# A change to a kernel

A Trainium2 kernel in raw Bass. Each change is traced through the code before it is run; then its result is given, and at the end why.

## The inputs

From the reference program:

~~~python
kernel_name = 'mk_lm_tower_d2_tok_ids1024_r4_b787ae'
~~~

The reference program's inputs, by name, type and shape:

~~~text
x: int32 [16, 128]
mask_BS_i1_0: int32 [16, 128]
itok_BS_0_511: int32 [16, 128]
L0_tok_word_emb: float32 [30522, 256]
L0_tok_pos_emb: float32 [128, 256]
L0_tok_type_emb: float32 [2, 256]
L0_tok_ln_gamma: float32 [256]
L0_tok_ln_beta: float32 [256]
L0_attn_Wq: float32 [256, 256]
L0_attn_bq: float32 [256]
L0_attn_Wk: float32 [256, 256]
L0_attn_bk: float32 [256]
L0_attn_Wv: float32 [256, 256]
L0_attn_bv: float32 [256]
L0_attn_Wo: float32 [256, 256]
L0_attn_bo: float32 [256]
L0_attn_Wfc: float32 [256, 256]
L0_attn_bfc: float32 [256]
L0_attn_proj: float32 [44, 16]
L0_ffn_prototypes: float32 [32, 256]
L0_ffn_B: float32 [32, 16, 256]
L0_ffn_A: float32 [32, 256, 16]
L0_ffn_bias: float32 [32, 256]
L0_ffn_temp: float32 []
L1_attn_Wq: float32 [256, 256]
L1_attn_Wk: float32 [256, 256]
L1_attn_Wv: float32 [256, 256]
L1_attn_Wo: float32 [256, 256]
L1_ffn_W1: float32 [1024, 256]
L1_ffn_b1: float32 [1024]
L1_ffn_W2: float32 [256, 1024]
L1_ffn_b2: float32 [256]
~~~

## The kernel

This version passes the check below. Parts that the changes do not touch are left out, as marked.

~~~python
from contextlib import ExitStack
import numpy as np
import concourse.bass as bass
from concourse import mybir
ALU = mybir.AluOpType
ACT = mybir.ActivationFunctionType
F32 = mybir.dt.float32
F16 = mybir.dt.float16
BF16 = mybir.dt.bfloat16
I32 = mybir.dt.int32
U32 = mybir.dt.uint32
AX_X = mybir.AxisListType.X
P = 128
D = 256
KC = D // P
TILES = 16
H = 16
DH = D // H
M = 44
HP = H // 2
MP = 2 * M
VA = DH + 1
PROTO = 32
RANK = 16
R2 = PROTO * RANK
F1 = 1024
FC = F1 // P
VOCAB, POS, TYPES = 30522, 128, 2
FEATURE_EPS = 1e-4
EMB_EPS, LN_EPS, QUANT_EPS = 1e-12, 1e-5, 1e-5
HIDDEN_SCORE = -1e30
SLOT = 64
PARTS = 3 * DH
KEYS = H * SLOT + DH
SPLIT_W = KEYS + H * SLOT
WS = 256.0
SKEW = {"E": -1, "P": 0, "F": 1, "R": 2, "M": 3}
FIRST_STEP, LAST_STEP = -1, TILES - 1 + SKEW["M"]
LOOP_FROM, LOOP_TO = SKEW["M"] + 1, TILES - 2
class Step:
    def __init__(self, i):
        self.i = i
        self.static = isinstance(i, int)
    def has(self, stage):
        return not self.static or 0 <= self.i - SKEW[stage] < TILES
    def tile(self, stage):
        return self.i - SKEW[stage]
    def before(self, stage):
        t = self.i - SKEW[stage]
        return min(max(t, 0), TILES) if self.static else t
    def after(self, stage):
        return self.before(stage) + (1 if self.has(stage) else 0)
    def next_gather(self):
        return not self.static or 0 <= self.i + 2 < TILES
def wait(eng, sem, count):
    if not (isinstance(count, int) and count <= 0):
        eng.wait_ge(sem, count)
def program(nc, A, out):
    with ExitStack() as ctx:
        def sb(name, shape, dt=F32):
            return ctx.enter_context(nc.sbuf_tensor(name, shape, dt))
        def sem(name):
            return ctx.enter_context(nc.semaphore(name))
        PS = ctx.enter_context(nc.psum_tensor("PS", [P, 8, 512], F32))
# ... lines 65 to 87 left out
        protoT = sb("protoT", [P, KC, PROTO])
        protoT2 = sb("protoT2", [P, KC, PROTO])
        proto_sq = sb("proto_sq", [P, KC, PROTO])
        p2 = sb("p2", [1, PROTO])
        fbT = sb("fbT", [P, KC, R2])
        faT = sb("faT", [P, R2 // P, D])
        fbias = sb("fbias", [PROTO, D])
        temp = sb("temp", [P, 4])
        iota_i = sb("iota_i", [P, PROTO], I32)
        iota = sb("iota", [P, PROTO])
        consts = sb("consts", [P, 4])
        halves = sb("halves", [P, PROTO])
        rope_cos = sb("rope_cos", [P, 2 * D])
        rope_sin = sb("rope_sin", [P, 2 * D])
        rwqk = sb("rwqk", [P, KC, 2 * D])
        rwv = sb("rwv", [P, KC, D])
        rwo = sb("rwo", [P, KC, D])
        mask_f = sb("mask_f", [P, 2, P])
        mask_qk = sb("mask_qk", [P, 4, P], BF16)
        mask_kq = sb("mask_kq", [P, 4, P], BF16)
        SPLITS = {"wqkT": (wqkT, 2 * D), "wvT": (wvT, D), "fbT": (fbT, R2), "protoT2": (protoT2, PROTO),
                  "rwqk": (rwqk, 2 * D), "rwv": (rwv, D)}
        whi = {k: sb(f"{k}_hi", [P, KC, n], F16) for k, (_, n) in SPLITS.items()}
        wlo = {k: sb(f"{k}_lo", [P, KC, n], F16) for k, (_, n) in SPLITS.items()}
        w1 = sb("w1", [P, KC * F1])
        w2 = sb("w2", [P, FC * D])
        wneg = sb("wneg", [P, F1])
        w1q = sb("w1q", [P, KC, F1], F16)
        w2q = sb("w2q", [P, FC, D])
        absum = sb("absum", [P, 2])
        thr = sb("thr", [P, 4])
        b1 = sb("b1", [P, FC])
        b2 = sb("b2", [P, D])
        hres = sb("hres", [P, TILES, D])
        def slots(o):
            return split[:, 0:2 * H * SLOT].rearrange("p (h s) -> p h s", s=SLOT)[:, :, o:o + DH]
        def h_of(t):
            return hres[:, bass.ds(t, 1), :].rearrange("p a n -> p (a n)")
# ... lines 126 to 130 left out
        LNS = ("E", "P", "F", "R", "M")
# ... lines 132 to 134 left out
        xn = {x: sb(f"xn{x}", [P, D]) for x in "PFRM"}
        xhi = {x: sb(f"xhi{x}", [P, KC, P], F16) for x in "PFRM"}
        xlo = {x: sb(f"xlo{x}", [P, KC, P], F16) for x in "PFRM"}
# ... lines 138 to 153 left out
        oden = sb("oden", [P, H])
        onorm = sb("onorm", [P, D])
        oT = sb("oT", [P, KC, P])
        ofb = sb("ofb", [P, D])
        xsq = sb("xsq", [P, D])
        x2 = sb("x2", [P, 1])
        d2 = sb("d2", [P, PROTO])
        dist = sb("dist", [P, PROTO])
        ndist = sb("ndist", [P, PROTO])
        top = sb("top", [P, 8])
        topi = sb("topi", [P, 8], U32)
        topf = sb("topf", [P, 2])
        gap = sb("gap", [P, 1])
        second = sb("second", [P, 1])
        wsum = sb("wsum", [P, 2])
# ... lines 169 to 178 left out
        rT = sb("rT", [P, 2 * H // 2, P], F16)
# ... lines 180 to 182 left out
        pfull = sb("pfull", [P, 4, 4, P])
        plo = sb("plo", [P, 4, 4, P], F16)
        rden = sb("rden", [P, H])
        rout = sb("rout", [P, D])
        roT = sb("roT", [P, KC, P])
        mh = sb("mh", [P, FC, P])
        hb = sb("hb", [P, D])
        outb = sb("outb", [P, D])
        ids_in = sem("ids_in"); load = {x: sem(f"weights_in_{x}") for x in "EPFRM"}
        proj_zero = sem("proj_zero"); proj_in = sem("proj_in")
        gathered = sem("gathered"); ids_ok = sem("ids_ok"); idx_ok = sem("idx_ok")
        g_const = sem("g_const"); v_const = sem("v_const"); s_const = sem("s_const")
        wof_ps = sem("wof_ps"); wof_ok = sem("wof_ok"); p2_ps = sem("p2_ps"); p2_ok = sem("p2_ok")
# ... lines 196 to 199 left out
        xT_ps = {x: sem(f"xT_ps_{x}") for x in "PFRM"}; xT_ok = {x: sem(f"xT_ok_{x}") for x in "PFRM"}
# ... lines 201 to 203 left out
        kb_ps = sem("kb_ps"); kb_ok = sem("kb_ok"); kd_ok = sem("kd_ok"); ke_ok = sem("ke_ok"); kp_ok = sem("kp_ok")
        ctx_ps = sem("ctx_ps"); ctx_ok = sem("ctx_ok")
        tdq_ps = sem("tdq_ps"); qb_ok = sem("qb_ok"); qd_ok = sem("qd_ok"); qe_ok = sem("qe_ok")
        qp_ps = sem("qp_ps"); qp_ok = sem("qp_ok")
        o_ps = sem("o_ps"); o_ok = sem("o_ok"); oT_ps = sem("oT_ps"); oT_ok = sem("oT_ok")
        of_ps = sem("of_ps"); hP_ok = sem("hP_ok")
        x2_ok = sem("x2_ok"); fh_ps = sem("fh_ps"); proto_ps = sem("proto_ps"); d2_ok = sem("d2_ok"); dist_ok = sem("dist_ok")
        gap_ok = sem("gap_ok"); second_ok = sem("second_ok"); gate_ok = sem("gate_ok"); hg_ok = sem("hg_ok")
        hgT_ps = sem("hgT_ps"); hgT_ok = sem("hgT_ok"); y_ps = sem("y_ps"); hF_ok = sem("hF_ok")
        rqk_ps = sem("rqk_ps"); rope_ok = sem("rope_ok"); rot_ok = sem("rot_ok")
        rv_ps = sem("rv_ps"); vhi_ok = sem("vhi_ok"); vlo_ok = sem("vlo_ok"); rT_ps = sem("rT_ps")
        rqT_ok = sem("rqT_ok"); rkT_ok = sem("rkT_ok"); rothi_ok = sem("rothi_ok"); rotlo_ok = sem("rotlo_ok")
        s1_ps = sem("s1_ps"); rmax_ok = sem("rmax_ok"); nmT_ps = sem("nmT_ps"); nmT_ok = sem("nmT_ok")
        s2_ps = sem("s2_ps"); phi_ok = sem("phi_ok"); plo_ok = sem("plo_ok"); pv_ps = sem("pv_ps"); ro_ok = sem("ro_ok")
        roT_ps = sem("roT_ps"); roT_ok = sem("roT_ok"); wo_ps = sem("wo_ps"); hR_ok = sem("hR_ok")
        xlo_ok = {x: sem(f"xlo_ok_{x}") for x in "PFRM"}; whi_ok = sem("whi_ok"); wlo_ok = sem("wlo_ok"); m_ps = sem("m_ps"); mh_ok = sem("mh_ok"); hb_ok = sem("hb_ok")
        y2_ps = sem("y2_ps"); out_ok = sem("out_ok"); stored = sem("stored")
        N_LOAD = {"E": 2, "P": 8, "F": 5, "R": 5, "M": 4}
        G_CONST, V_CONST = 14, 9
        block = ctx.enter_context(nc.Block())
        @block.sync
        def _(sp):
            def get(x, dst, src):
                sp.dma_start(dst, src).then_inc(load[x], 16)
# ... lines 228 to 260 left out
        def _(g):
            def held(sem_, count):
                wait(g, sem_, count)
                g.sem_inc(g_held, 1)
            tables = (A["word"], A["pos"], A["type"])
            def gather(t):
                held(idx_ok, t)
                g.tensor_copy(idx[:, :].unsqueeze(2), ids[:, :, bass.ds(t, 1)]).then_inc(idx_ok, 1)
                held(idx_ok, t + 1)
                for k in range(3):
                    g.indirect_dma_start(emb[:, k, :], None, tables[k],
                                         bass.IndirectOffsetOnAxis(idx[:, k:k + 1], 0)).then_inc(gathered, 16)
# ... lines 273 to 298 left out
            def ln_power(x, t, eps_col):
                wait(g, ln_v[x], 3 * t + 2)
                g.tensor_tensor(rstd[x][:, 0:1], mv[x][:, 1:2], consts[:, eps_col:eps_col + 1], ALU.add)\
                    .then_inc(ln_g[x], 1)
                wait(g, ln_g[x], 2 * t + 1)
                g.tensor_tensor(rstd[x][:, 1:2], rstd[x][:, 0:1], consts[:, 0:1], ALU.pow).then_inc(ln_g[x], 1)
            def step(s):
                if s.has("R"):
                    t = s.tile("R")
# ... lines 308 to 311 left out
                if s.has("E"):
                    t = s.tile("E")
                    wait(g, gathered, 48 * t + 48)
                    g.tensor_tensor(esum1[:, :], emb[:, 0, :], emb[:, 1, :], ALU.add).then_inc(e_sum, 1)
                    wait(g, e_sum, 2 * t + 1)
                    g.tensor_tensor(esum[:, :], esum1[:, :], emb[:, 2, :], ALU.add).then_inc(e_sum, 1)
                if s.has("R"):
                    t = s.tile("R")
                    wait(g, rothi_ok, 3 * t + 1)
                    g.tensor_tensor(slots(32), rot[:, :, :], slots(16), ALU.subtract).then_inc(rotlo_ok, 1)
                if s.has("M"):
                    t = s.tile("M")
                    if s.static and t == 0:
                        g.wait_ge(load["M"], 16 * N_LOAD["M"])
                    wait(g, hR_ok, t + 1)
                    wait(g, out_ok, t)
                    g.tensor_tensor(hb[:, :], h_of(t), b2[:, :], ALU.add).then_inc(hb_ok, 1)
                if s.has("F"):
                    t = s.tile("F")
                    wait(g, d2_ok, t + 1)
                    g.tensor_tensor(dist[:, :], d2[:, :], halves[:, :], ALU.pow).then_inc(dist_ok, 1)
                if s.has("E"):
                    t = s.tile("E")
                    ln_power("E", t, 1)
                    wait(g, ln_v["E"], 3 * t + 3)
                    g.tensor_tensor(escaled[:, :], ehat[:, :], gamma[:, :], ALU.mult).then_inc(e_out, 1)
                    wait(g, e_out, 2 * t + 1)
                    g.tensor_tensor(h_of(t), escaled[:, :], beta[:, :], ALU.add).then_inc(e_out, 1)
                    if s.next_gather():
                        gather(t + 1)
                    ln_power("P", t, 2)
                if s.has("F"):
                    ln_power("R", s.tile("F"), 2)
                if s.has("P"):
                    ln_power("F", s.tile("P"), 2)
                if s.has("R"):
                    ln_power("M", s.tile("R"), 2)
# ... lines 349 to 355 left out
        def _(v):
            def held(sem_, count):
                wait(v, sem_, count)
                v.sem_inc(v_held, 1)
            def bc(ap, shape):
                return ap.to_broadcast(shape)
            v.wait_ge(ids_in, 16)
            for k, n in enumerate((VOCAB, POS, TYPES)):
                v.tensor_scalar(ids_neg[:, k, :], ids[:, k, :], 0.0, float(n), ALU.is_lt, ALU.mult).then_inc(v_const, 1)
            for k in range(3):
                v.wait_ge(v_const, k + 1)
                v.tensor_tensor(ids[:, k, :], ids[:, k, :], ids_neg[:, k, :], ALU.add).then_inc(v_const, 1)
            for k, n in enumerate((VOCAB, POS, TYPES)):
                v.wait_ge(v_const, 4 + k)
                v.tensor_scalar(ids[:, k, :], ids[:, k, :], 0.0, float(n - 1), ALU.max, ALU.min).then_inc(ids_ok, 1)
            def norm_stats(x, t, src, sem_, count):
                held(sem_, count)
                v.bn_stats(stats[x][:, :], src).then_inc(ln_v[x], 1)
                held(ln_v[x], 3 * t + 1)
                v.bn_aggr(mv[x][:, :], stats[x][:, :]).then_inc(ln_v[x], 1)
            def norm_apply(x, t, src, dst):
                wait(v, ln_g[x], 2 * t + 2)
                v.tensor_scalar(dst, src, mv[x][:, 0:1], rstd[x][:, 1:2], ALU.subtract, ALU.mult)\
                    .then_inc(ln_v[x], 1)
            def td(bank):
                return PS[:, bank:bank + 2, 0:8 * M].rearrange("p b (h m) -> p b h m", m=M)
            def heads(tile_):
                return tile_[:, :].rearrange("p (b h m) -> p b h m", b=2, m=M)
            def per_head(ap):
                return bc(ap.rearrange("p (b h) -> p b h", b=2).unsqueeze(3), [P, 2, 8, M])
            def setup_p():
                v.wait_ge(proj_in, 16 * 8)
                v.tensor_scalar(proj[:, :], proj[:, :], 0.5, None, ALU.mult).then_inc(s_const, 1)
                v.memset(va[:, :, :], 1.0).then_inc(s_const, 1)
                v.wait_ge(s_const, 2)
                v.wait_ge(wof_ps, 3)
                v.tensor_copy(wof[:, :, :], PS[:, 4:6, 0:D]).then_inc(wof_ok, 1)
                v.wait_ge(load["P"], 16 * N_LOAD["P"])
                v.tensor_tensor(bof[:, :], PS[:, 6, 0:D], bfc[:, :], ALU.add).then_inc(wof_ok, 1)
                v.wait_ge(wof_ok, 2)
                split_weights("wqkT", 1)
                split_weights("wvT", 2)
            def split_weights(name, n):
                v.wait_ge(whi_ok, n)
                v.scalar_tensor_tensor(out=wlo[name][:, :, :], in0=SPLITS[name][0][:, :, :], scalar=WS,
                                       in1=whi[name][:, :, :], op0=ALU.mult, op1=ALU.subtract).then_inc(wlo_ok, 1)
            def setup_f():
                v.wait_ge(load["F"], 16 * N_LOAD["F"])
                v.tensor_tensor(proto_sq[:, :, :], protoT[:, :, :], protoT[:, :, :], ALU.mult).then_inc(p2_ok, 1)
                v.tensor_scalar(protoT2[:, :, :], protoT[:, :, :], -2.0, None, ALU.mult).then_inc(p2_ok, 1)
                v.wait_ge(g_const, 17)
                v.tensor_copy(iota[:, :], iota_i[:, :]).then_inc(p2_ok, 1)
                v.tensor_scalar(temp[:, 1:2], temp[:, 0:1], -1.0, None, ALU.mult).then_inc(p2_ok, 1)
                v.wait_ge(p2_ok, 4)
                v.tensor_tensor(temp[:, 2:3], temp[:, 0:1], temp[:, 1:2], ALU.max).then_inc(p2_ok, 1)
                v.wait_ge(p2_ok, 5)
                v.tensor_scalar(temp[:, 3:4], temp[:, 2:3], 0.1, -WS ** 0.5, ALU.max, ALU.mult).then_inc(p2_ok, 1)
                v.wait_ge(p2_ok, 6)
                v.reciprocal(temp[:, 2:3], temp[:, 3:4]).then_inc(p2_ok, 1)
                v.wait_ge(p2_ok, 7)
                v.wait_ge(p2_ps, 1)
                v.tensor_scalar(p2[:, :], PS[0:1, 6, 0:PROTO], WS, None, ALU.mult).then_inc(p2_ok, 1)
                split_weights("fbT", 3)
                split_weights("protoT2", 4)
            def setup_rm():
                v.memset(split[:, :], 0.0).then_inc(tern_abs, 1)
                v.memset(vhi[:, :, :], 1.0).then_inc(tern_abs, 1)
                v.memset(vlo[:, :, :], 0.0).then_inc(tern_abs, 1)
                v.wait_ge(load["R"], 16 * N_LOAD["R"])
                for table in (rope_cos, rope_sin):
                    v.tensor_scalar(table[:, 0:D], table[:, 0:D], 0.25 / WS, None, ALU.mult).then_inc(tern_abs, 1)
                    v.tensor_scalar(table[:, D:], table[:, D:], 1.0 / WS, None, ALU.mult).then_inc(tern_abs, 1)
                v.tensor_copy(ident_b[:, :], ident[:, :]).then_inc(tern_abs, 1)
                v.tensor_copy(ident_h[:, :], ident[:, :]).then_inc(tern_abs, 1)
                v.tensor_copy(head_row[:, :, :], bc(ident[0:H, 0:H].unsqueeze(2), [H, H, P])).then_inc(tern_abs, 1)
                split_weights("rwqk", 5)
                split_weights("rwv", 6)
                v.tensor_copy(mask_qk[:, :, :], bc(mask_f[:, 0:1, :], [P, 4, P])).then_inc(tern_abs, 1)
                v.tensor_copy(mask_kq[:, :, :], bc(mask_f[:, 1:2, :], [P, 4, P])).then_inc(tern_abs, 1)
                v.wait_ge(load["M"], 16 * N_LOAD["M"])
                v.tensor_reduce(absum[:, 0:1], w1[:, :], AX_X, ALU.add, apply_absolute_value=True).then_inc(tern_abs, 1)
                v.tensor_reduce(absum[:, 1:2], w2[:, :], AX_X, ALU.add, apply_absolute_value=True).then_inc(tern_abs, 1)
                v.wait_ge(tern_ps, 1)
                v.tensor_scalar(thr[:, 0:2], PS[:, 6, 0:2], 1.0 / (D * F1), QUANT_EPS, ALU.mult, ALU.add)\
                    .then_inc(tern, 1)
                v.wait_ge(tern, 1)
                v.tensor_scalar(thr[:, 2:4], thr[:, 0:2], -0.5, None, ALU.mult).then_inc(tern, 1)
                v.wait_ge(tern, 2)
                v.tensor_scalar(thr[:, 0:2], thr[:, 0:2], 0.5, None, ALU.mult).then_inc(tern, 1)
                v.wait_ge(tern, 3)
                n = 3
                for k, (w, dst) in enumerate(((w1, w1q[:, :, :].rearrange("p c n -> p (c n)")),
                                              (w2, w2q[:, :, :].rearrange("p c n -> p (c n)")))):
                    for o in (0, F1):
                        v.tensor_scalar(wneg[:, :], w[:, o:o + F1], thr[:, 2 + k:3 + k], None, ALU.is_lt)\
                            .then_inc(tern, 1)
                        v.wait_ge(tern, n + 1)
                        v.scalar_tensor_tensor(out=dst[:, o:o + F1], in0=w[:, o:o + F1], scalar=thr[:, k:k + 1],
                                               in1=wneg[:, :], op0=ALU.is_gt, op1=ALU.subtract).then_inc(tern, 1)
                        n += 2
                        v.wait_ge(tern, n)
            def x_lo(x, t, bank):
                wait(v, xT_ok[x], t + 1)
                v.tensor_tensor(xlo[x][:, :, :], PS[:, bank, 0:D].rearrange("p (c n) -> p c n", c=KC),
                                xhi[x][:, :, :], ALU.subtract).then_inc(xlo_ok[x], 1)
            def by_head(ap):
                return ap.rearrange("p (h d) -> p h d", d=DH)
            def step(s):
                if s.has("R"):
                    t = s.tile("R")
# ... lines 466 to 473 left out
                if s.has("P"):
                    t = s.tile("P")
# ... lines 476 to 478 left out
                    v.scalar_tensor_tensor(out=qkT[:, :, :], in0=PS[:, 7, :].rearrange("p (c n) -> p c n", c=4),
                                           scalar=1.0 / WS, in1=bc(bqk[:, :].unsqueeze(2), [P, 4, P]),
                                           op0=ALU.mult, op1=ALU.add).then_inc(qk_ok, 1)
                if s.has("F"):
                    x_lo("F", s.tile("F"), 5)
                if s.has("R"):
                    t = s.tile("R")
                    wait(v, vhi_ok, t + 1)
                    wait(v, pv_ps, t)
                    v.scalar_tensor_tensor(out=vlo[:, :, 0:DH], in0=by_head(PS[:, 0, 0:D]), scalar=1.0 / WS,
                                           in1=vhi[:, :, 0:DH], op0=ALU.mult, op1=ALU.subtract).then_inc(vlo_ok, 1)
                if s.has("M"):
                    x_lo("M", s.tile("M"), 1)
                if s.has("P"):
                    t = s.tile("P")
                    wait(v, v_ps, t + 1)
                    wait(v, ctx_ps, t)
                    v.scalar_tensor_tensor(out=va[:, :, 0:DH], in0=by_head(PS[:, 7, 0:D]), scalar=1.0 / WS,
                                           in1=by_head(bv[:, :]), op0=ALU.mult, op1=ALU.add).then_inc(v_ok, 1)
                if s.has("E"):
                    t = s.tile("E")
                    norm_stats("E", t, esum[:, :], e_sum, 2 * t + 2)
                if s.has("P"):
                    t = s.tile("P")
                    wait(v, tdk_ps, t + 1)
                    v.tensor_reduce(kmx[:, :].rearrange("p (b h) -> p b h", b=2), td(4), AX_X, ALU.max)\
                        .then_inc(kmx_ok, 1)
                if s.has("R"):
                    t = s.tile("R")
                    wait(v, rT_ps, t + 1)
                    wait(v, s2_ps, t)
                    v.tensor_copy(rT[:, 0:HP, :].rearrange("p c n -> p (c n)"), PS[:, 0, :].bitcast(F16))\
                        .then_inc(rqT_ok, 1)
                if s.has("P"):
                    t = s.tile("P")
                    wait(v, kmxT_ps, t + 1)
                    v.tensor_reduce(kmx_row[:, :], PS[0:H, 6, 0:P], AX_X, ALU.max).then_inc(kdiag_ok, 1)
                    wait(v, kdiag_ok, 2 * t + 1)
                    v.tensor_scalar(kdiag[:, :], ident[0:H, 0:H], kmx_row[:, 0:1], None, ALU.mult)\
                        .then_inc(kdiag_ok, 1)
                if s.has("F"):
                    t = s.tile("F")
                    wait(v, proto_ps, t + 1)
                    wait(v, x2_ok, t + 1)
                    v.tensor_scalar(d2[:, :], PS[:, 6, 0:PROTO], x2[:, 0:1], 0.0, ALU.add, ALU.max).then_inc(d2_ok, 1)
                if s.has("P"):
                    t = s.tile("P")
                    wait(v, kb_ok, t + 1)
                    wait(v, ke_ok, t)
                    v.tensor_tensor(heads(kd), td(4), per_head(kb[:, 0:H]), ALU.subtract).then_inc(kd_ok, 1)
                if s.has("E"):
                    t = s.tile("E")
                    norm_apply("E", t, esum[:, :], ehat[:, :])
                if s.has("R"):
                    t = s.tile("R")
                    wait(v, s1_ps, t + 1)
                    wait(v, nmT_ps, t)
                    v.tensor_reduce(negmax[:, :].rearrange("p (c j) -> p j c", j=4),
                                    PS[:, 0:4, :].rearrange("p j (c k) -> p j c k", c=4), AX_X, ALU.max,
                                    negate=True).then_inc(rmax_ok, 1)
                if s.has("F"):
                    t = s.tile("F")
                    wait(v, dist_ok, t + 1)
                    v.tensor_scalar(ndist[:, :], dist[:, :], temp[:, 2:3], None, ALU.mult).then_inc(gap_ok, 1)
                    held(gap_ok, 5 * t + 1)
                    v.max(top[:, :], ndist[:, :]).then_inc(gap_ok, 1)
                    held(gap_ok, 5 * t + 2)
                    v.max_index(topi[:, :], top[:, :], ndist[:, :]).then_inc(gap_ok, 1)
                    v.tensor_tensor(gap[:, :], top[:, 1:2], top[:, 0:1], ALU.subtract).then_inc(gap_ok, 1)
                    wait(v, gap_ok, 5 * t + 4)
                    v.tensor_copy(topf[:, :], topi[:, 0:2]).then_inc(gap_ok, 1)
                if s.has("P"):
                    t = s.tile("P")
                    wait(v, ke_ok, t + 1)
                    wait(v, ctx_ps, t)
                    v.tensor_scalar(kp[:, :], ke[:, :], FEATURE_EPS, None, ALU.add).then_inc(kp_ok, 1)
                if s.has("F"):
                    t = s.tile("F")
                    wait(v, gap_ok, 5 * t + 5)
                    wait(v, second_ok, t + 1)
                    wait(v, hF_ok, t)
                    v.tensor_scalar(wsum[:, 0:1], second[:, :], 1.0, None, ALU.add).then_inc(gate_ok, 1)
                    v.tensor_scalar(gate1[:, :], iota[:, :], topf[:, 1:2], second[:, 0:1], ALU.is_equal, ALU.mult)\
                        .then_inc(gate_ok, 1)
                    wait(v, gate_ok, 4 * t + 2)
                    v.reciprocal(wsum[:, 1:2], wsum[:, 0:1]).then_inc(gate_ok, 1)
                    wait(v, hgT_ps, t)
                    v.scalar_tensor_tensor(out=hg[:, R2:], in0=iota[:, :], scalar=topf[:, 0:1], in1=gate1[:, :],
                                           op0=ALU.is_equal, op1=ALU.add).then_inc(gate_ok, 1)
                    wait(v, gate_ok, 4 * t + 4)
                    wait(v, fh_ps, t + 1)
                    v.scalar_tensor_tensor(out=hg[:, 0:R2].rearrange("p (e r) -> p e r", r=RANK),
                                           in0=PS[:, 7, :].rearrange("p (e r) -> p e r", r=RANK), scalar=1.0 / WS,
                                           in1=bc(hg[:, R2:].unsqueeze(2), [P, PROTO, RANK]), op0=ALU.mult,
                                           op1=ALU.mult).then_inc(hg_ok, 1)
                if s.has("E"):
                    t = s.tile("E")
                    norm_stats("P", t, h_of(t), e_out, 2 * t + 2)
                if s.has("P"):
                    t = s.tile("P")
# ... lines 579 to 581 left out
                    wait(v, qb_ok, 2 * t + 1)
                    v.tensor_tensor(qb[:, :], qmx[:, :], kb[:, H:], ALU.add).then_inc(qb_ok, 1)
                    wait(v, qb_ok, 2 * t + 2)
                    wait(v, qe_ok, t)
                    v.tensor_tensor(heads(qd), td(4), per_head(qb[:, :]), ALU.subtract).then_inc(qd_ok, 1)
                if s.has("M"):
                    t = s.tile("M")
# ... lines 589 to 592 left out
                if s.has("E"):
                    t = s.tile("E")
                    wait(v, xT_ps["P"], t)
                    norm_apply("P", t, h_of(t), xn["P"][:, :])
                if s.has("P"):
                    t = s.tile("P")
# ... lines 599 to 602 left out
                if s.has("R"):
                    t = s.tile("R")
# ... lines 605 to 609 left out
                if s.has("F"):
                    t = s.tile("F")
# ... lines 612 to 615 left out
                if s.has("P"):
                    t = s.tile("P")
# ... lines 618 to 622 left out
                    v.tensor_tensor(by_head(onorm[:, :]), o[:, :, 0:DH], bc(oden[:, :].unsqueeze(2), [P, H, DH]),
                                    ALU.mult).then_inc(o_ok, 1)
                if s.has("F"):
                    t = s.tile("F")
                    wait(v, xT_ps["R"], t)
                    norm_apply("R", t, h_of(t), xn["R"][:, :])
                if s.has("E"):
                    t = s.tile("E")
                    wait(v, v_ps, t)
                    x_lo("P", t, 0)
                if s.has("R"):
                    t = s.tile("R")
                    wait(v, pv_ps, t + 1)
                    o = PS[:, 5, 0:H * VA].rearrange("p (h d) -> p h d", d=VA)
                    v.reciprocal(rden[:, :], o[:, :, DH]).then_inc(ro_ok, 1)
                    wait(v, ro_ok, 2 * t + 1)
                    wait(v, roT_ps, t)
                    v.tensor_tensor(by_head(rout[:, :]), o[:, :, 0:DH], bc(rden[:, :].unsqueeze(2), [P, H, DH]),
                                    ALU.mult).then_inc(ro_ok, 1)
                if s.has("P"):
                    t = s.tile("P")
                    wait(v, of_ps, t + 1)
                    v.tensor_tensor(ofb[:, :], PS[:, 6, 0:D], bof[:, :], ALU.add).then_inc(hP_ok, 1)
                    wait(v, hP_ok, 2 * t + 1)
                    v.scalar_tensor_tensor(out=h_of(t), in0=ofb[:, :], scalar=0.0, in1=h_of(t),
                                           op0=ALU.max, op1=ALU.add).then_inc(hP_ok, 1)
                    norm_stats("F", t, h_of(t), hP_ok, 2 * t + 2)
                if s.has("F"):
                    t = s.tile("F")
                    wait(v, rv_ps, t)
                    x_lo("R", t, 1)
                if s.has("R"):
                    t = s.tile("R")
                    wait(v, wo_ps, t + 1)
                    v.tensor_tensor(h_of(t), PS[:, 5, 0:D], h_of(t), ALU.add).then_inc(hR_ok, 1)
                    norm_stats("M", t, h_of(t), hR_ok, t + 1)
                if s.has("P"):
                    t = s.tile("P")
                    wait(v, xT_ps["F"], t)
                    wait(v, x2_ok, t)
                    norm_apply("F", t, h_of(t), xn["F"][:, :])
                if s.has("R"):
                    t = s.tile("R")
# ... lines 666 to 680 left out
        def _(a):
            def copy(dst, src, bias=0.0):
                return a.activation(dst, src, ACT.Identity if bias else ACT.Copy, bias=bias)
            def x_hi(x, t, bank, reader):
                wait(a, xT_ps[x], t + 1)
                wait(a, reader, t)
                copy(xhi[x][:, :, :], PS[:, bank, 0:D].rearrange("p (c n) -> p c n", c=KC)).then_inc(xT_ok[x], 1)
            def split_weights(name):
                a.activation(whi[name][:, :, :], SPLITS[name][0][:, :, :], ACT.Copy, scale=WS).then_inc(whi_ok, 1)
            def step(s):
                if s.has("F"):
                    x_hi("F", s.tile("F"), 5, proto_ps)
                if s.has("R"):
                    t = s.tile("R")
# ... lines 695 to 698 left out
                    a.activation(vhi[:, :, 0:DH], PS[:, 0, 0:D].rearrange("p (h d) -> p h d", d=DH), ACT.Copy,
                                 scale=1.0 / WS).then_inc(vhi_ok, 1)
                if s.has("M"):
                    x_hi("M", s.tile("M"), 1, m_ps)
                if s.has("P"):
                    t = s.tile("P")
# ... lines 705 to 707 left out
                if s.has("R"):
                    t = s.tile("R")
                    wait(a, rot_ok, t + 1)
                    wait(a, rT_ps, t)
                    wait(a, rotlo_ok, t)
                    copy(slots(16), rot[:, :, :]).then_inc(rothi_ok, 1)
                    copy(slots(0)[:, 0:H, :], rot[:, 0:H, :]).then_inc(rothi_ok, 1)
                    copy(slots(48)[:, H:, :], rot[:, H:, :]).then_inc(rothi_ok, 1)
                if s.has("F"):
                    t = s.tile("F")
                    wait(a, ln_v["F"], 3 * t + 3)
                    wait(a, d2_ok, t)
                    a.activation(xsq[:, :], xn["F"][:, :], ACT.Square, scale=WS ** 0.5, accum_out=x2[:, 0:1])\
                        .then_inc(x2_ok, 1)
                if s.has("M"):
                    t = s.tile("M")
                    wait(a, m_ps, t + 1)
                    wait(a, y2_ps, t)
                    for m in range(FC):
                        last = a.activation(mh[:, m, :], PS[:, 2 + m // 4, m % 4 * P:(m % 4 + 1) * P], ACT.Relu,
                                            bias=b1[:, m:m + 1])
                    last.then_inc(mh_ok, 1)
                if s.has("R"):
                    t = s.tile("R")
                    wait(a, rT_ps, t + 1)
                    wait(a, s2_ps, t)
                    copy(rT[:, HP:, :].rearrange("p c n -> p (c n)"), PS[:, 1, :].bitcast(F16)).then_inc(rkT_ok, 1)
                if s.has("P"):
                    t = s.tile("P")
                    wait(a, kb_ps, t + 1)
                    wait(a, qb_ok, 2 * t)
                    wait(a, kd_ok, t)
                    copy(kb[:, :], PS[:, 6, 0:2 * H]).then_inc(kb_ok, 1)
                    wait(a, kd_ok, t + 1)
                    wait(a, kp_ok, t)
                    a.activation(ke[:, :], kd[:, :], ACT.Exp).then_inc(ke_ok, 1)
                if s.has("F"):
                    t = s.tile("F")
                    wait(a, gap_ok, 5 * t + 4)
                    wait(a, gate_ok, 4 * t)
                    a.activation(second[:, :], gap[:, :], ACT.Exp).then_inc(second_ok, 1)
                if s.has("F"):
                    t = s.tile("F")
                    wait(a, hgT_ps, t + 1)
                    wait(a, y_ps, t)
                    copy(hgT[:, :, :], PS[:, 7, :].rearrange("p (c n) -> p c n", c=4)).then_inc(hgT_ok, 1)
                    copy(gT[:, :], PS[0:PROTO, 6, 0:P]).then_inc(hgT_ok, 1)
                if s.has("R"):
                    t = s.tile("R")
                    wait(a, nmT_ps, t + 1)
                    wait(a, s2_ps, t)
                    copy(negmaxT[:, :], PS[0:H, 0, 0:P // 2].bitcast(F16)).then_inc(nmT_ok, 1)
                if s.has("P"):
                    t = s.tile("P")
# ... lines 762 to 764 left out
                if s.has("R"):
                    t = s.tile("R")
                    wait(a, s2_ps, t + 1)
                    wait(a, pv_ps, t)
                    wait(a, plo_ok, 2 * t)
# ... lines 770 to 773 left out
                if s.has("P"):
                    t = s.tile("P")
# ... lines 776 to 779 left out
                if s.has("E"):
                    x_hi("P", s.tile("E"), 0, v_ps)
                if s.has("P"):
                    t = s.tile("P")
# ... lines 784 to 786 left out
                if s.has("F"):
                    x_hi("R", s.tile("F"), 1, rv_ps)
                if s.has("R"):
                    t = s.tile("R")
# ... lines 791 to 814 left out
        def _(pe):
            def transpose2(bank, x):
                for c in range(KC):
                    last = pe.transpose(PS[:, bank, c * P:(c + 1) * P], x[:, c * P:(c + 1) * P], ident[:, :])
                return last
            def token_major(dst, x, w):
                for c in range(KC):
                    last = pe.matmul(dst, x[:, c, :], w[:, c, :], start=(c == 0), stop=(c == KC - 1))
                return last
            def split_product(dst, x, w, first=True, last_=True):
                n = 0
                for c in range(KC):
                    for xp, wp in ((xhi, whi), (xhi, wlo), (xlo, whi)):
                        last = pe.matmul(dst, xp[x][:, c, :], wp[w][:, c, :], start=(first and n == 0),
                                         stop=(last_ and n == 3 * KC - 1))
                        n += 1
                return last
            def features(bank, c0):
                for c in range(KC):
                    last = pe.matmul(PS[:, bank + c, 0:8 * M], qkT[:, c0 + c, :], proj[:, :], start=True, stop=True)
                return last
            def step(s):
                E_, P_, F_, R_, M_ = (s.has(x) for x in "EPFRM")
                e, p, f, r, m = (s.tile(x) for x in "EPFRM")
# ... lines 839 to 903 left out
                if R_:
                    wait(pe, rothi_ok, 3 * r + 3)
                    wait(pe, rotlo_ok, r + 1)
                    wait(pe, vlo_ok, r + 1)
                    wait(pe, xT_ok["M"], s.after("M"))
                    wait(pe, xlo_ok["M"], s.after("M"))
                    for base, bank in ((0, 0), (KEYS, 1)):
                        for c in range(HP):
                            last = pe.transpose(PS[:, bank, c * P // 2:(c + 1) * P // 2].bitcast(F16),
                                                split[:, base + c * P:base + (c + 1) * P], ident_h[:, :])
                    last.then_inc(rT_ps, 1)
                if F_:
                    wait(pe, kdiag_ok, 2 * s.after("P"))
                    wait(pe, hgT_ok, 2 * f)
                    split_product(PS[:, 6, 0:PROTO], "F", "protoT2", last_=False)
                    pe.matmul(PS[:, 6, 0:PROTO], ones[0:1, :], p2[0:1, :], start=False, stop=True)\
                        .then_inc(proto_ps, 1)
                if P_:
                    wait(pe, sq_ok, p + 1)
                    wait(pe, kdiag_ok, 2 * p + 2)
                    wait(pe, d2_ok, s.after("F"))
                    for c in range(KC):
                        pe.matmul(PS[:, 6, 0:H], sqT[:, 2 + c, :], half_sq[:, c, :], start=(c == 0), stop=False)
                    pe.matmul(PS[:, 6, 0:H], ones[0:H, :], kdiag[:, :], start=False, stop=True)
                    for c in range(KC):
                        last = pe.matmul(PS[:, 6, H:2 * H], sqT[:, c, :], half_sq[:, c, :],
                                         start=(c == 0), stop=(c == KC - 1))
                    last.then_inc(kb_ps, 1)
                if R_:
                    wait(pe, rqT_ok, r + 1)
                    wait(pe, rkT_ok, r + 1)
                    wait(pe, mh_ok, s.after("M"))
                    for j in range(4):
                        pe.matmul(PS[:, j, :], ident_b[:, :], mask_qk[:, :, :].rearrange("p c k -> p (c k)"),
                                  start=True, stop=False, skip_group_check=True)
                    for h in range(H):
                        o = SLOT * (h % 2)
                        last = pe.matmul(PS[:, h % 4, h // 4 * P:(h // 4 + 1) * P], rT[o:o + PARTS, h // 2, :],
                                         rT[o:o + PARTS, HP + h // 2, :], start=False, stop=True,
                                         skip_group_check=True)
                    last.then_inc(s1_ps, 1)
                if M_:
                    wait(pe, mh_ok, m + 1)
                    wait(pe, kb_ok, s.after("P"))
                    wait(pe, d2_ok, s.after("F"))
                    for j in range(FC):
                        last = pe.matmul(PS[:, 6, 0:D], mh[:, j, :], w2q[:, j, :], start=(j == 0), stop=(j == FC - 1))
                    last.then_inc(y2_ps, 1)
                if P_:
                    wait(pe, kd_ok, p + 1)
                    features(4, 0).then_inc(tdq_ps, 1)
                if F_:
                    wait(pe, hg_ok, f + 1)
                    wait(pe, kb_ok, s.after("P"))
                    wait(pe, out_ok, s.after("M"))
                    for c in range(R2 // P):
                        pe.transpose(PS[:, 7, c * P:(c + 1) * P], hg[:, c * P:(c + 1) * P], ident[:, :])
                    pe.transpose(PS[0:PROTO, 6, 0:P], hg[:, R2:], ident[:, :]).then_inc(hgT_ps, 1)
                if R_:
                    wait(pe, rmax_ok, r + 1)
                    pe.transpose(PS[0:H, 0, 0:P // 2].bitcast(F16), negmax[:, :], ident_h[:, :]).then_inc(nmT_ps, 1)
                    for j in (1, 2, 3, 0):
                        if j == 0:
# ... lines 967 to 973 left out
                    for h in range(H):
                        last = pe.matmul(PS[:, h % 4, h // 4 * P:(h // 4 + 1) * P], head_row[:, h, :], negmaxT[:, :],
                                         start=False, stop=True, skip_group_check=True)
                    last.then_inc(s2_ps, 1)
                if P_:
                    wait(pe, qe_ok, p + 1)
# ... lines 980 to 1078 left out
def rotary_tables():
    inv = (np.float32(1.0) / np.power(np.float32(10000.0), np.arange(0, DH, 2, dtype=np.float32) / np.float32(DH)))
    theta = np.arange(P, dtype=np.float32)[:, None] * inv.astype(np.float32)[None, :]
    cos, sin = np.cos(theta).astype(np.float32), np.sin(theta).astype(np.float32)
    signed = np.stack([-sin, sin], axis=-1).reshape(P, DH)
    return np.tile(np.repeat(cos, 2, axis=-1), (1, 2 * H)), np.tile(signed, (1, 2 * H))
def kernel(**inputs):
# ... lines 1086 to 1088 left out
    def cols(x, n):
        return x.reshape(n, P).T
# ... lines 1091 to 1108 left out
    for name, x in laid.items():
        x = np.ascontiguousarray(x)
        arrays[f"in_{name}"] = x
        aps[name] = nc.dram_tensor(f"in_{name}", x.shape, mybir.dt.from_np(x.dtype), kind="ExternalInput").ap()
    out = nc.dram_tensor("out_0", (TILES, P, D), F32, kind="ExternalOutput").ap()
# ... lines 1114 to 1117 left out
~~~

## The check

Each version is built for the chip and then run in the instruction-level simulator with its race detector on. The run must end, and the outputs must be finite and agree with the reference within bounds. A version can fail by a data race, a semaphore race, a deadlock, NaN or inf, wrong values, a read of memory that it has not written, or a refusal by the build. The simulator fills memory that was never written with NaN and refuses most reads of bytes that still belong to an earlier tile.

## Change 1, to the kernel above

~~~diff
--- before.py
+++ after.py
@@ -96,7 +96,7 @@
         iota_i = sb("iota_i", [P, PROTO], I32)
         iota = sb("iota", [P, PROTO])
         consts = sb("consts", [P, 4])
-        halves = sb("halves", [P, PROTO])
+        halves = sb("halves", [P, 2])
         rope_cos = sb("rope_cos", [P, 2 * D])
         rope_sin = sb("rope_sin", [P, 2 * D])
         rwqk = sb("rwqk", [P, KC, 2 * D])
@@ -113,7 +113,7 @@
         w2 = sb("w2", [P, FC * D])
         wneg = sb("wneg", [P, F1])
         w1q = sb("w1q", [P, KC, F1], F16)
-        w2q = sb("w2q", [P, FC, D])
+        w2q = sb("w2q", [P, FC, D], F16)
         absum = sb("absum", [P, 2])
         thr = sb("thr", [P, 4])
         b1 = sb("b1", [P, FC])
@@ -157,9 +157,9 @@
         ofb = sb("ofb", [P, D])
         xsq = sb("xsq", [P, D])
         x2 = sb("x2", [P, 1])
-        d2 = sb("d2", [P, PROTO])
-        dist = sb("dist", [P, PROTO])
-        ndist = sb("ndist", [P, PROTO])
+        nd2 = sb("nd2", [P, PROTO])
+        near = sb("near", [P, 2])
+        dist = sb("dist", [P, 2])
         top = sb("top", [P, 8])
         topi = sb("topi", [P, 8], U32)
         topf = sb("topf", [P, 2])
@@ -186,6 +186,8 @@
         rout = sb("rout", [P, D])
         roT = sb("roT", [P, KC, P])
         mh = sb("mh", [P, FC, P])
+        mhi = sb("mhi", [P, FC, P], F16)
+        mlo = sb("mlo", [P, FC, P], F16)
         hb = sb("hb", [P, D])
         outb = sb("outb", [P, D])
         ids_in = sem("ids_in"); load = {x: sem(f"weights_in_{x}") for x in "EPFRM"}
@@ -207,7 +209,7 @@
         qp_ps = sem("qp_ps"); qp_ok = sem("qp_ok")
         o_ps = sem("o_ps"); o_ok = sem("o_ok"); oT_ps = sem("oT_ps"); oT_ok = sem("oT_ok")
         of_ps = sem("of_ps"); hP_ok = sem("hP_ok")
-        x2_ok = sem("x2_ok"); fh_ps = sem("fh_ps"); proto_ps = sem("proto_ps"); d2_ok = sem("d2_ok"); dist_ok = sem("dist_ok")
+        x2_ok = sem("x2_ok"); fh_ps = sem("fh_ps"); proto_ps = sem("proto_ps"); d2_ok = sem("d2_ok"); near_ok = sem("near_ok"); dist_ok = sem("dist_ok")
         gap_ok = sem("gap_ok"); second_ok = sem("second_ok"); gate_ok = sem("gate_ok"); hg_ok = sem("hg_ok")
         hgT_ps = sem("hgT_ps"); hgT_ok = sem("hgT_ok"); y_ps = sem("y_ps"); hF_ok = sem("hF_ok")
         rqk_ps = sem("rqk_ps"); rope_ok = sem("rope_ok"); rot_ok = sem("rot_ok")
@@ -216,7 +218,7 @@
         s1_ps = sem("s1_ps"); rmax_ok = sem("rmax_ok"); nmT_ps = sem("nmT_ps"); nmT_ok = sem("nmT_ok")
         s2_ps = sem("s2_ps"); phi_ok = sem("phi_ok"); plo_ok = sem("plo_ok"); pv_ps = sem("pv_ps"); ro_ok = sem("ro_ok")
         roT_ps = sem("roT_ps"); roT_ok = sem("roT_ok"); wo_ps = sem("wo_ps"); hR_ok = sem("hR_ok")
-        xlo_ok = {x: sem(f"xlo_ok_{x}") for x in "PFRM"}; whi_ok = sem("whi_ok"); wlo_ok = sem("wlo_ok"); m_ps = sem("m_ps"); mh_ok = sem("mh_ok"); hb_ok = sem("hb_ok")
+        xlo_ok = {x: sem(f"xlo_ok_{x}") for x in "PFRM"}; whi_ok = sem("whi_ok"); wlo_ok = sem("wlo_ok"); m_ps = sem("m_ps"); mh_ok = sem("mh_ok"); mlo_ok = sem("mlo_ok"); hb_ok = sem("hb_ok")
         y2_ps = sem("y2_ps"); out_ok = sem("out_ok"); stored = sem("stored")
         N_LOAD = {"E": 2, "P": 8, "F": 5, "R": 5, "M": 4}
         G_CONST, V_CONST = 14, 9
@@ -326,10 +328,13 @@
                     wait(g, hR_ok, t + 1)
                     wait(g, out_ok, t)
                     g.tensor_tensor(hb[:, :], h_of(t), b2[:, :], ALU.add).then_inc(hb_ok, 1)
+                    wait(g, mh_ok, 2 * t + 2)
+                    wait(g, y2_ps, t)
+                    g.tensor_tensor(mlo[:, :, :], mh[:, :, :], mhi[:, :, :], ALU.subtract).then_inc(mlo_ok, 1)
                 if s.has("F"):
                     t = s.tile("F")
-                    wait(g, d2_ok, t + 1)
-                    g.tensor_tensor(dist[:, :], d2[:, :], halves[:, :], ALU.pow).then_inc(dist_ok, 1)
+                    wait(g, near_ok, t + 1)
+                    g.tensor_tensor(dist[:, :], near[:, :], halves[:, :], ALU.pow).then_inc(dist_ok, 1)
                 if s.has("E"):
                     t = s.tile("E")
                     ln_power("E", t, 1)
@@ -402,7 +407,7 @@
             def setup_f():
                 v.wait_ge(load["F"], 16 * N_LOAD["F"])
                 v.tensor_tensor(proto_sq[:, :, :], protoT[:, :, :], protoT[:, :, :], ALU.mult).then_inc(p2_ok, 1)
-                v.tensor_scalar(protoT2[:, :, :], protoT[:, :, :], -2.0, None, ALU.mult).then_inc(p2_ok, 1)
+                v.tensor_scalar(protoT2[:, :, :], protoT[:, :, :], 2.0, None, ALU.mult).then_inc(p2_ok, 1)
                 v.wait_ge(g_const, 17)
                 v.tensor_copy(iota[:, :], iota_i[:, :]).then_inc(p2_ok, 1)
                 v.tensor_scalar(temp[:, 1:2], temp[:, 0:1], -1.0, None, ALU.mult).then_inc(p2_ok, 1)
@@ -414,7 +419,7 @@
                 v.reciprocal(temp[:, 2:3], temp[:, 3:4]).then_inc(p2_ok, 1)
                 v.wait_ge(p2_ok, 7)
                 v.wait_ge(p2_ps, 1)
-                v.tensor_scalar(p2[:, :], PS[0:1, 6, 0:PROTO], WS, None, ALU.mult).then_inc(p2_ok, 1)
+                v.tensor_scalar(p2[:, :], PS[0:1, 6, 0:PROTO], -WS, None, ALU.mult).then_inc(p2_ok, 1)
                 split_weights("fbT", 3)
                 split_weights("protoT2", 4)
             def setup_rm():
@@ -503,12 +508,6 @@
                     wait(v, tdk_ps, t + 1)
                     v.tensor_reduce(kmx[:, :].rearrange("p (b h) -> p b h", b=2), td(4), AX_X, ALU.max)\
                         .then_inc(kmx_ok, 1)
-                if s.has("R"):
-                    t = s.tile("R")
-                    wait(v, rT_ps, t + 1)
-                    wait(v, s2_ps, t)
-                    v.tensor_copy(rT[:, 0:HP, :].rearrange("p c n -> p (c n)"), PS[:, 0, :].bitcast(F16))\
-                        .then_inc(rqT_ok, 1)
                 if s.has("P"):
                     t = s.tile("P")
                     wait(v, kmxT_ps, t + 1)
@@ -516,11 +515,17 @@
                     wait(v, kdiag_ok, 2 * t + 1)
                     v.tensor_scalar(kdiag[:, :], ident[0:H, 0:H], kmx_row[:, 0:1], None, ALU.mult)\
                         .then_inc(kdiag_ok, 1)
+                if s.has("R"):
+                    t = s.tile("R")
+                    wait(v, rT_ps, t + 1)
+                    wait(v, s2_ps, t)
+                    v.tensor_copy(rT[:, 0:HP, :].rearrange("p c n -> p (c n)"), PS[:, 0, :].bitcast(F16))\
+                        .then_inc(rqT_ok, 1)
                 if s.has("F"):
                     t = s.tile("F")
                     wait(v, proto_ps, t + 1)
                     wait(v, x2_ok, t + 1)
-                    v.tensor_scalar(d2[:, :], PS[:, 6, 0:PROTO], x2[:, 0:1], 0.0, ALU.add, ALU.max).then_inc(d2_ok, 1)
+                    v.tensor_scalar(nd2[:, :], PS[:, 6, 0:PROTO], x2[:, 0:1], 0.0, ALU.subtract, ALU.min).then_inc(d2_ok, 1)
                 if s.has("P"):
                     t = s.tile("P")
                     wait(v, kb_ok, t + 1)
@@ -538,15 +543,17 @@
                                     negate=True).then_inc(rmax_ok, 1)
                 if s.has("F"):
                     t = s.tile("F")
+                    held(d2_ok, t + 1)
+                    v.max(top[:, :], nd2[:, :]).then_inc(gap_ok, 1)
+                    wait(v, gap_ok, 4 * t + 1)
+                    v.tensor_scalar(near[:, :], top[:, 0:2], -1.0, None, ALU.mult).then_inc(near_ok, 1)
+                    held(near_ok, t + 1)
+                    v.max_index(topi[:, :], top[:, :], nd2[:, :]).then_inc(gap_ok, 1)
+                    wait(v, gap_ok, 4 * t + 2)
+                    v.tensor_copy(topf[:, :], topi[:, 0:2]).then_inc(gap_ok, 1)
                     wait(v, dist_ok, t + 1)
-                    v.tensor_scalar(ndist[:, :], dist[:, :], temp[:, 2:3], None, ALU.mult).then_inc(gap_ok, 1)
-                    held(gap_ok, 5 * t + 1)
-                    v.max(top[:, :], ndist[:, :]).then_inc(gap_ok, 1)
-                    held(gap_ok, 5 * t + 2)
-                    v.max_index(topi[:, :], top[:, :], ndist[:, :]).then_inc(gap_ok, 1)
-                    v.tensor_tensor(gap[:, :], top[:, 1:2], top[:, 0:1], ALU.subtract).then_inc(gap_ok, 1)
-                    wait(v, gap_ok, 5 * t + 4)
-                    v.tensor_copy(topf[:, :], topi[:, 0:2]).then_inc(gap_ok, 1)
+                    v.tensor_scalar(gap[:, :], dist[:, 1:2], dist[:, 0:1], temp[:, 2:3], ALU.subtract, ALU.mult)\
+                        .then_inc(gap_ok, 1)
                 if s.has("P"):
                     t = s.tile("P")
                     wait(v, ke_ok, t + 1)
@@ -554,7 +561,7 @@
                     v.tensor_scalar(kp[:, :], ke[:, :], FEATURE_EPS, None, ALU.add).then_inc(kp_ok, 1)
                 if s.has("F"):
                     t = s.tile("F")
-                    wait(v, gap_ok, 5 * t + 5)
+                    wait(v, gap_ok, 4 * t + 3)
                     wait(v, second_ok, t + 1)
                     wait(v, hF_ok, t)
                     v.tensor_scalar(wsum[:, 0:1], second[:, :], 1.0, None, ALU.add).then_inc(gate_ok, 1)
@@ -639,6 +646,10 @@
                     wait(v, roT_ps, t)
                     v.tensor_tensor(by_head(rout[:, :]), o[:, :, 0:DH], bc(rden[:, :].unsqueeze(2), [P, H, DH]),
                                     ALU.mult).then_inc(ro_ok, 1)
+                if s.has("F"):
+                    t = s.tile("F")
+                    wait(v, rv_ps, t)
+                    x_lo("R", t, 1)
                 if s.has("P"):
                     t = s.tile("P")
                     wait(v, of_ps, t + 1)
@@ -647,10 +658,6 @@
                     v.scalar_tensor_tensor(out=h_of(t), in0=ofb[:, :], scalar=0.0, in1=h_of(t),
                                            op0=ALU.max, op1=ALU.add).then_inc(hP_ok, 1)
                     norm_stats("F", t, h_of(t), hP_ok, 2 * t + 2)
-                if s.has("F"):
-                    t = s.tile("F")
-                    wait(v, rv_ps, t)
-                    x_lo("R", t, 1)
                 if s.has("R"):
                     t = s.tile("R")
                     wait(v, wo_ps, t + 1)
@@ -722,11 +729,14 @@
                 if s.has("M"):
                     t = s.tile("M")
                     wait(a, m_ps, t + 1)
-                    wait(a, y2_ps, t)
+                    wait(a, mlo_ok, t)
                     for m in range(FC):
                         last = a.activation(mh[:, m, :], PS[:, 2 + m // 4, m % 4 * P:(m % 4 + 1) * P], ACT.Relu,
                                             bias=b1[:, m:m + 1])
                     last.then_inc(mh_ok, 1)
+                    wait(a, mh_ok, 2 * t + 1)
+                    wait(a, y2_ps, t)
+                    copy(mhi[:, :, :], mh[:, :, :]).then_inc(mh_ok, 1)
                 if s.has("R"):
                     t = s.tile("R")
                     wait(a, rT_ps, t + 1)
@@ -743,7 +753,7 @@
                     a.activation(ke[:, :], kd[:, :], ACT.Exp).then_inc(ke_ok, 1)
                 if s.has("F"):
                     t = s.tile("F")
-                    wait(a, gap_ok, 5 * t + 4)
+                    wait(a, gap_ok, 4 * t + 4)
                     wait(a, gate_ok, 4 * t)
                     a.activation(second[:, :], gap[:, :], ACT.Exp).then_inc(second_ok, 1)
                 if s.has("F"):
@@ -932,7 +942,7 @@
                 if R_:
                     wait(pe, rqT_ok, r + 1)
                     wait(pe, rkT_ok, r + 1)
-                    wait(pe, mh_ok, s.after("M"))
+                    wait(pe, mh_ok, 2 * s.after("M"))
                     for j in range(4):
                         pe.matmul(PS[:, j, :], ident_b[:, :], mask_qk[:, :, :].rearrange("p c k -> p (c k)"),
                                   start=True, stop=False, skip_group_check=True)
@@ -943,11 +953,13 @@
                                          skip_group_check=True)
                     last.then_inc(s1_ps, 1)
                 if M_:
-                    wait(pe, mh_ok, m + 1)
+                    wait(pe, mlo_ok, m + 1)
                     wait(pe, kb_ok, s.after("P"))
                     wait(pe, d2_ok, s.after("F"))
-                    for j in range(FC):
-                        last = pe.matmul(PS[:, 6, 0:D], mh[:, j, :], w2q[:, j, :], start=(j == 0), stop=(j == FC - 1))
+                    for part in (mhi, mlo):
+                        for j in range(FC):
+                            last = pe.matmul(PS[:, 6, 0:D], part[:, j, :], w2q[:, j, :],
+                                             start=(part is mhi and j == 0), stop=(part is mlo and j == FC - 1))
                     last.then_inc(y2_ps, 1)
                 if P_:
                     wait(pe, kd_ok, p + 1)
~~~

### Trace

1. Hunks in order.
- `halves` shrinks to [P, 2]; `w2q` becomes F16.
- `d2`, `dist`, `ndist` become `nd2` [P, 32], `near` [P, 2] and `dist` [P, 2].
- `mhi`, `mlo` F16 are added, with semaphores `near_ok` and `mlo_ok`.
- GpSimd: a `mlo` subtract in M; the pow reads `near`.
- Vector setup: `protoT2` sign is flipped, and `p2` is scaled by -WS.
- Vector step: the `rqT` copy moves behind `kdiag`; `nd2` is formed with subtract and min; the top-2 chain is rewritten, `gap_ok` 4 per tile; `x_lo("R")` moves ahead of the P residual.
- Scalar: `mh` waits on `mlo_ok`; a new `mhi` copy makes `mh_ok` 2 per tile; `second` waits 4t+4.
- Tensor: s1 waits `2 * s.after("M")`; y2 becomes 16 fp16 matmuls into bank 6.

2. Space. `mhi` and `mlo` take 8*128*2 = 2048 bytes each per partition. `w2q` gives back 8*256*2 = 4096. The distance buffers and `halves` shrink by several hundred bytes in all. The total falls.

3. Sign algebra. Bank 6 held WS*(-2x·p + |p|²) and now holds WS*(2x·p - |p|²). `x2` is WS|x|² because Square uses scale `WS ** 0.5`. Subtracting x2 and taking min with 0 gives -WS*d². Max then yields the nearest first, as before. `near` is -top, so it is non-negative before the pow. `temp[:, 2:3]` is 1/(max(|t|, 0.1)*-16). The old gap was dist1*temp - dist0*temp; the new one is `(dist1 - dist0) * temp`, the same value and at most 0. The Exp cannot overflow.

4. `gap_ok` counts. Tile 0: max 1, max_index 2, topf 3, gap 4. Tile 1: 5 to 8. Tile 15: 61 to 64. The waits are 4t+1 before `near`, 4t+2 before the `topf` copy, 4t+3 before the gate reads `topf`, and 4t+4 on ScalarE before `second` reads `gap`. Every increment comes from VectorE, a strict FIFO queue, and 4t+3 is met by the topf copy, issued before the gap instruction. Does any same-engine read lack its wait? `v.max` reads nd2 behind `held(d2_ok, t + 1)`; max_index reads top behind both `wait(v, gap_ok, 4 * t + 1)` and `held(near_ok, t + 1)`; the gap reads `dist` behind `wait(v, dist_ok, t + 1)`. The Trainium skill's warning on Vector read-after-write in the VectorE page is met for each.

5. Held count: two calls before (5t+1, 5t+2), two now (d2_ok, near_ok). The `v_held` total per step is unchanged, so an unseen reset or final count on it is not disturbed.

6. Reuse across tiles. `near` for tile t+1 is written after VectorE passed `dist_ok` t+1, which the pow of tile t raises after reading it. `dist` for t+1 is written after `near_ok` t+2, whose producer sits behind the gap instruction of tile t in the Vector queue. `gap` for t+1 is written after VectorE passed `second_ok` t+1 in the gate of tile t. `x2` is still guarded by `wait(a, d2_ok, t)`. All covered.

7. `mh` traffic. Tile 0: the Relu group raises mh_ok to 1, then `wait(a, mh_ok, 2 * t + 1)` admits the copy, which raises it to 2. GpSimd waits for 2, writes `mlo`, and mlo_ok is 1. Tile 1: `wait(a, mlo_ok, t)` asks 1 before overwriting `mh`; the same wait covers the earlier `mhi` read by GpSimd, and `wait(a, y2_ps, t)` covers the PE read of `mhi`. `mlo` is overwritten only after `wait(g, y2_ps, t)`. PE reads `mhi` and `mlo` behind `wait(pe, mlo_ok, m + 1)`, which follows mh_ok 2m+2. No gap at tile 1, 8 or 15.

8. s1 writes banks 2 and 3, which the Relu reads. At step 3, M tile 0, after("M") is 1 and the wait is 2; at step 17, M tile 14, it is 30. Could an unseen PE wait on mh_ok, left in the old scale, become too weak? The printed s1 wait of the prior step already orders every earlier Relu read before later PE writes. Step 18 (M tile 15, no R) follows the s1 of step 17, which waited for 30, so the earlier tiles are covered.

9. Does GpSimd blocking on mh_ok close a cycle? GpSimd in M needs ScalarE's `mhi`, which needs m_ps. PE's s1 waits on mh_ok of the same tile and no m_ps increment is printed between rT and s1, so m_ps is issued before rT. ScalarE ahead of mh needs, among others, `rot_ok`, `ln_v["F"]` from the previous step, and x_hi of M. GpSimd's rotlo comes before its M block and needs only `rothi_ok`, which ScalarE issues before mh. VectorE's `norm_apply("E")` now waits longer for ln_g, but x_lo("M") lies ahead of it on that queue. `y2_ps, t` and `mlo_ok, t` refer to the previous step. No cycle in the printed lines; part of the PE step is left out.

10. The moved `rqT`. PE order is rT, proto, kb, s1. Proto waits on kdiag, which no longer sits behind the rqT copy; s1 still has `wait(pe, rqT_ok, r + 1)` before writing bank 0. The ordering that matters stays explicit.

11. The moved `x_lo("R")`. It waits on `xT_ok["R"]`, fed by x_hi("R") from the R norm_apply, which is earlier on VectorE. `rv_ps` t is R tile t-1, this step's R work, done before its pv result. The P residual behind it needs only of_ps, whose inputs (onorm) are issued earlier. Bank 6 reuse after `ofb`: the F norm depends on hP_ok, and the next kmx is behind it on VectorE. The PE lines placing xT of R and the of product are left out, so this rests on the data dependencies seen.

12. Operands. `mlo` is fp32 minus fp16 to fp16 on GpSimd, all in SBUF, partition-local. mhi, mlo and w2q are all fp16, with an fp32 PSUM target and one 256-column group in bank 6: start at mhi j=0, stop at mlo j=7. Ternary values -1, 0, 1 are exact in fp16; the hi plus lo pair keeps about 22 bits. Hidden sums of 256 normalised terms stay far below the fp16 maximum. The `gap` instruction has two fp32 pointer scalars, which the VectorE operand page permits.

13. Names. `d2`, `ndist` as buffers have no printed user left. The `halves` fill is left out; `halves[:, :]` matches [P, 2] in the pow.

14. Weighing: no printed line gives a certain fault. The riskiest new access is ScalarE overwriting `mh` and `mhi` while GpSimd and PE may still read them, closed by `wait(a, mlo_ok, t)` and `wait(a, y2_ps, t)`. The residual doubt is a cycle or stale count in the left-out PE lines. The forecast is a pass.

Verdict before the run: it passes the check (chance of passing: 85 in 100).

### Result

The version deadlocked.

~~~text
DeadlockException: Deadlock detected!
simulate(): machine quiescent with 14 timeline(s) still parked — deadlock:
  Core 0: PL waits for DVE, DVE waits for PL.
  The program has branches, so an instruction said to be still to come may never run.
  Core 0: PL is stuck at I-214 (TensorTensor, kernel.py:337): near_ok (Sem175) is 0 and must be >= 1. DVE I-754 (TensorScalarPtr, kernel.py:549) would add 1, but comes 3 instructions after I-749, where DVE is stuck; 6 more instructions would add to it.
  Core 0: DVE is stuck at I-749 (TensorScalarPtr, kernel.py:383): ln_
~~~

## Trying a fix

The message shows PL at the pow, needing near_ok 1 while it is 0, and DVE at I-749, line 383, the `tensor_scalar` of `norm_apply`. The text is cut at `ln_`; that this is the E norm waiting on `ln_g["E"]` is inferred from queue order. GpSimd runs the F pow before `ln_power("E", t, 1)`. VectorE runs `norm_apply("E", ...)` before the `near` product, I-754. Each waits for work queued behind the other's wait, first when F tile 0 meets an E tile. The change's `wait(g, near_ok, t + 1)` set it off: the old `d2_ok` was raised before the E norm. With the GpSimd order kept, `near` must be raised before that norm. Moving only max and `near` up supplies this and keeps the GpSimd order; moving the pow would also need the E block split ahead of P.

~~~diff
--- before.py
+++ after.py
@@ -532,4 +532,10 @@
                     wait(v, ke_ok, t)
                     v.tensor_tensor(heads(kd), td(4), per_head(kb[:, 0:H]), ALU.subtract).then_inc(kd_ok, 1)
+                if s.has("F"):
+                    t = s.tile("F")
+                    held(d2_ok, t + 1)
+                    v.max(top[:, :], nd2[:, :]).then_inc(gap_ok, 1)
+                    wait(v, gap_ok, 4 * t + 1)
+                    v.tensor_scalar(near[:, :], top[:, 0:2], -1.0, None, ALU.mult).then_inc(near_ok, 1)
                 if s.has("E"):
                     t = s.tile("E")
@@ -544,8 +550,4 @@
                 if s.has("F"):
                     t = s.tile("F")
-                    held(d2_ok, t + 1)
-                    v.max(top[:, :], nd2[:, :]).then_inc(gap_ok, 1)
-                    wait(v, gap_ok, 4 * t + 1)
-                    v.tensor_scalar(near[:, :], top[:, 0:2], -1.0, None, ALU.mult).then_inc(near_ok, 1)
                     held(near_ok, t + 1)
                     v.max_index(topi[:, :], top[:, :], nd2[:, :]).then_inc(gap_ok, 1)
~~~

`near` now depends only on VectorE work ahead of the E norm, so the pow can finish and `ln_power("E", t, 1)` follows. The `gap_ok` and `near_ok` counts, the number of `held` calls and the space stay as they were. `near` and `top` are still overwritten only after the previous tile's `dist_ok` and `near_ok` waits. The remaining risk is a second fault hidden by this early stop, in the `mh_ok` scale or the moved `x_lo("R")` against left-out PE lines. Chance of passing: 82 in 100.

The patched version passed the check.

The pass confirms that raising `near_ok` ahead of the E norm cures the cycle; the patched version was not run on a chip. No hidden fault showed, though no run tested `mh_ok` or the moved `x_lo("R")` alone. The forecast's "depends only on VectorE work" is false: `nd2` waits for `proto_ps` and `x2_ok`, and `kd`, queued ahead, for `kb_ok`. The change stays whole; the E norm now queues behind max and `near`.

## Why change 1 failed

Each engine's stream stops at an unmet wait, so two engines block for good when each increment lies behind the other's wait. The message shows it: PL waits for DVE, and DVE waits for PL. Before the change the pow waited on `d2_ok`, which VectorE raises ahead of `norm_apply("E")`. A chip would hang too (not run), since the Trainium skill's page on debugging hangs names unsatisfiable semaphore waits as a cause.

The trace in hindsight. Step 9 went wrong. It noted that `norm_apply("E")` "now waits longer for ln_g", tested the new `mh_ok` wait of GpSimd against `x_lo("M")`, placed the `y2_ps` wait in the previous step, and closed with "No cycle in the printed lines". The remaining new GpSimd wait, `wait(g, near_ok, t + 1)`, was never placed in the two queues. Steps 4 and 6 relied on `near_ok` for read ordering and buffer reuse, and took for granted that its increment could be reached.

Listing both engines in step order would have shown it. At step 1 the E tile is 2, so VectorE asks `ln_g["E"]` for 6, while tiles 0 and 1 gave 4 and the other two increments stand behind the pow. The patched version keeps the GpSimd order and puts the `near_ok` increment ahead of that norm.

Step 14 was false too where it said that "no printed line gives a certain fault": it placed the residual doubt in left-out Tensor lines, though the deciding lines are printed. The sign algebra and the `gap_ok` counts of steps 3 and 4 stand on recount.

To carry over. When a change moves a cross-engine wait to a semaphore raised later in the producer's queue, list every wait the producer must pass before that increment, and check that no increment those waits still need stands behind the moved wait, either on the waiting engine itself or through a third engine that waits for it.
